# A change to a kernel

A Trainium2 kernel in raw Bass. Each change is traced through the code before it is run; then its result is given, and at the end why.

## The inputs

From the reference program:

~~~python
kernel_name = 'mk_sandwich_d4_jaxref_r8_18dee2'
~~~

The reference program's inputs, by name, type and shape:

~~~text
L0_attn_x: float32 [8, 256, 128]
L0_attn_qkv_w: float32 [128, 384]
L0_attn_qkv_b: float32 [384]
L0_attn_out_w: float32 [128, 128]
L0_attn_out_b: float32 [128]
L0_ffn_sg: float32 [352, 128]
L0_ffn_su: float32 [352, 128]
L0_ffn_sd: float32 [128, 352]
L0_ffn_rg: float32 [7, 352, 128]
L0_ffn_ru: float32 [7, 352, 128]
L0_ffn_rd: float32 [7, 128, 352]
L0_ffn_wr: float32 [7, 128]
L0_ffn_rb: float32 [7]
L1_attn_w_qkv: float32 [128, 384]
L1_attn_w_out: float32 [128, 128]
L1_attn_b_out: float32 [128]
L1_ffn_Wp1: float32 [128, 128]
L1_ffn_bp1: float32 [128]
L1_ffn_Wp2: float32 [128, 8]
L1_ffn_bp2: float32 [8]
L1_ffn_W1: float32 [8, 128, 256]
L1_ffn_b1: float32 [8, 256]
L1_ffn_W2: float32 [8, 256, 128]
L1_ffn_b2: float32 [8, 128]
L1_ffn_Wo: float32 [128, 128]
L1_ffn_bo: float32 [128]
L2_attn_Wq: float32 [128, 1024]
L2_attn_Wk: float32 [128, 256]
L2_attn_Wv: float32 [128, 256]
L2_attn_Wpost: float32 [1024, 128]
L2_ffn_Wp1: float32 [128, 128]
L2_ffn_bp1: float32 [128]
L2_ffn_Wp2: float32 [128, 8]
L2_ffn_bp2: float32 [8]
L2_ffn_W1: float32 [8, 128, 256]
L2_ffn_b1: float32 [8, 256]
L2_ffn_W2: float32 [8, 256, 128]
L2_ffn_b2: float32 [8, 128]
L2_ffn_Wo: float32 [128, 128]
L2_ffn_bo: float32 [128]
L3_attn_Wq: float32 [128, 128]
L3_attn_Wk: float32 [128, 128]
L3_attn_Wv: float32 [128, 128]
L3_attn_Wo: float32 [128, 128]
L3_ffn_centroid: float32 [8, 128]
L3_ffn_Wg: float32 [8, 128, 342]
L3_ffn_bg: float32 [8, 342]
L3_ffn_W1: float32 [8, 128, 342]
L3_ffn_b1: float32 [8, 342]
L3_ffn_W2: float32 [8, 342, 128]
L3_ffn_b2: float32 [8, 128]
~~~

## The kernel

This version passes the check below. Parts that the changes do not touch are left out, as marked.

~~~python
from contextlib import ExitStack
import numpy as np
import concourse.bass as bass
from concourse import mybir
F32 = mybir.dt.float32
F32R = mybir.dt.float32r
U32 = mybir.dt.uint32
I32 = mybir.dt.int32
BF16 = mybir.dt.bfloat16
ALU = mybir.AluOpType
ACT = mybir.ActivationFunctionType
AX = mybir.AxisListType.X
P = 128
SEQS = 8
SEQ = 256
T = SEQ // P
TILES = SEQS * T
NH = 16
NG = 4
HG = NH // NG
# ... lines 21 to 33 left out
class Signal:
# ... lines 35 to 38 left out
    def at(self, i, c, back=0):
# ... lines 40 to 101 left out
        self.ps = ctx.enter_context(nc.psum_tensor(f"{name}_banks", [P, 8, BANK], F32))
# ... lines 103 to 112 left out
class Norm:
# ... lines 114 to 123 left out
    def moments(self, nc, dve, chain, src):
        for j in range(self.n):
            last = nc.vector.bn_stats(self.stats[:, j, :], src(j))
        last.then_inc(chain.next(), 1)
        dve.wait_ge(chain.sem, chain.so_far())
        own_wait(dve, self.waited)
        for j in range(self.n):
            last = nc.vector.bn_aggr(self.mean_var[:, j, :], self.stats[:, j, :])
        last.then_inc(chain.next(), 1)
        dve.wait_ge(chain.sem, chain.so_far())
        nc.vector.tensor_scalar(self.var[:, :], self.mean_var[:, :, 1], EPS, None, ALU.add).then_inc(
            self.var_ready.sem, 1)
    def power(self, nc, pool, i, minus_half):
        pool.wait_ge(self.var_ready.sem, self.var_ready.at(i, 1))
# ... lines 138 to 142 left out
def add_normed(nc, dve, chain, norm, i, x, tile0, f):
    dve.wait_ge(norm.rstd_ready.sem, norm.rstd_ready.at(i, 1))
    for j in range(norm.n):
        last = norm.apply(nc, j, f[:, j, :], f[:, j, :])
    last.then_inc(chain.next(), 1)
    dve.wait_ge(chain.sem, chain.so_far())
    for j in range(norm.n):
        last = nc.vector.tensor_tensor(x[:, tile0 + j, :], x[:, tile0 + j, :], f[:, j, :], ALU.add)
# ... lines 151 to 158 left out
        eng.wait_ge(self.sem, self.n)
def attention8(nc, g, layer, key, prefetch=None, background=None):
    causal, rope = layer == 0, layer == 1
    HS = 3 if causal else 4
    S = 2 * HS
    SCALE = float(D8) ** -0.5
# ... lines 165 to 171 stand in the diff
        ps = st.ps
        at = columns(g.w[key], ATT8[layer])
        spread = st.sb("spread", [P, 16, P], F32R)
        if causal:
            masks = st.sb("masks", [P, 2, BANK], BF16)
            ident16 = st.sb("ident16", [P, P], BF16)
# ... lines 178 to 180 left out
        qk = st.sb("qk", [P, 2 * SEQ])
        rot = st.sb("rot", [P, 2 * SEQ])
        hi = st.sb("hi", [P, 2 * SEQ], F32R)
        lo = st.sb("lo", [P, 2 * SEQ], F32R)
        QT = [st.sb(f"QT{k}", [P, NG, SEQ], F32R) for k in range(3)]
        KT = [st.sb(f"KT{k}", [P, NG, SEQ], F32R) for k in range(3)]
        V = [st.sb(f"V{k}", [P, T, NH, COLS]) for k in range(4)]
        rowmax = [st.sb(f"rowmax{k}", [P, T, NH]) for k in range(2)]
        mrow = [st.sb(f"mrow{h}", [2 * NG, SEQ], F32R) for h in range(2)]
        probs = [st.sb(f"probs{h}", [P, HS, 2, BANK]) for h in range(2)]
        raw = st.sb("raw", [P, NG, SEQ])
        recip = st.sb("recip", [P, T, NH])
# ... lines 193 to 200 left out
        (in_var, in_rstd, y_ready, yT_ps, yT_ready, qk_ps, cos_ready, rot_ps, rot_ready, qk_ready, hi_ready, lo_ready, v_ps,
         v_ready, stack_ps, stack_ready) = (st.sem(n) for n in (
             "in_var", "in_rstd", "y_ready", "yT_ps", "yT_ready", "qk_ps", "cos_ready", "rot_ps", "rot_ready", "qk_ready",
             "hi_ready", "lo_ready", "v_ps", "v_ready", "stack_ps", "stack_ready"))
        (score_ps, rowmax_ready, max_ps, mrow_ready, sT_ps, exp_done, pv_done, raw_ready, picked, cx_ready, cxT_ps,
         cxT_ready, out_ps, f_ready, out_var, out_rstd, fn_ready, x_done) = (st.sem(n) for n in (
             "score_ps", "rowmax_ready", "max_ps", "mrow_ready", "sT_ps", "exp_done", "pv_done", "raw_ready", "picked",
             "cx_ready", "cxT_ps", "cxT_ready", "out_ps", "f_ready", "out_var", "out_rstd", "fn_ready", "x_done"))
        masked = st.sem("masked")
        mrow_placed = [st.sem(f"mrow_placed{h}") for h in range(2)]
        steps = Count(st.sem("dve_steps"))
        Q_HI, Q_LO, K_HI, K_LO = (4 * k for k in range(4))
        valid = range(SEQS)
        SLOTS = SEQS + 5
# ... lines 215 to 220 stand in the diff
            if causal:
                return i, h, {0: (0, 1), 1: (), 2: (2, 3)}[k]
            return i, h, (k,)
        @block.sync
        def _(sp):
            if prefetch:
                prefetch(sp)
            def place(i, h):
                sp.wait_ge(mrow_ready, 2 * i + h + 1)
                for jj in range(2):
                    r = 32 * (2 * pair(i, h) + jj) + ROWS
# ... lines 232 to 239 left out
        def _(pool):
            if causal:
# ... lines 242 to 245 left out
                v = probs[h][:, k, :, :].rearrange("p j (b q) -> p j b q", q=P if k == 2 else SEQ)[:, :, :, 0:P]
                n = v.shape[2]
                nc.gpsimd.affine_select(v, v, [[0, 2], [0, n], [1, P]], ALU.is_ge, zero, base=0,
                                        channel_multiplier=-1).then_inc(masked, 1)
            def step(s, u):
# ... lines 251 to 274 stand in the diff
                                            ALU.add).then_inc(x_done, 1)
            for s in range(SLOTS):
                for u in range(S):
                    step(s, u)
            pool.wait_ge(x_done, SEQS)
        @block.vector
        def _(dve):
            for k in range(4):
                nc.vector.memset(V[k][:, :, :, DV:COLS], 0.0)
                nc.vector.memset(V[k][:, :, :, D8:DV], 1.0).then_inc(constants, 1)
            dve.wait_ge(g.loaded["shared"], 48)
            if causal:
# ... lines 287 to 290 left out
            def moments(k, i, src, done):
                for j in range(T):
                    last = nc.vector.bn_stats(stats[k][:, i, j, :], src(j))
                steps.after(last)
                steps.wait(dve)
                own_wait(dve, st.dve_waited)
                for j in range(T):
                    last = nc.vector.bn_aggr(mv[k][:, i, j, :], stats[k][:, i, j, :])
                steps.after(last)
                steps.wait(dve)
                nc.vector.tensor_scalar(var[k][:, i, :], mv[k][:, i, :, 1], EPS, None, ALU.add).then_inc(done, 1)
            def maxima(i, u):
                h, k = u // HS, u % HS
                j = 2 * pair(i, h)
                dve.wait_ge(score_ps, S * i + u + 1)
                if u == 0 and i >= 2:
                    dve.wait_ge(max_ps, 2 * i - 2)
                rm = rowmax[i % 2].rearrange("p t (j b) -> p t j b", b=HG)
                if causal and k == 0:
                    o, src = rm[:, 0, j:j + 2, :], ps[:, 2:4, :].rearrange("p j (b k) -> p j b k", b=HG)
                else:
# ... lines 312 to 339 stand in the diff
                        dve.wait_ge(constants, 4)
                    if ip >= 4:
                        dve.wait_ge(pv_done, 4 * (ip - 3))
                    vb = at["vb"].rearrange("p (o h d) -> p o h d", o=1, h=NH).to_broadcast([P, T, NH, D8])
                    nc.vector.tensor_tensor(V[ip % 4][:, :, :, 0:D8],
                                            ps[:, 0, 0:SEQ].rearrange("p (t h d) -> p t h d", t=T, h=NH), vb,
                                            ALU.add).then_inc(v_ready, 1)
# ... lines 347 to 353 stand in the diff
                    if i0 >= 2:
                        dve.wait_ge(yT_ps, i0 - 1)
                    for j in range(T):
                        last = nc.vector.tensor_scalar(y[i0 % 2][:, j, :], x[:, i0 * T + j, :], mv["in"][:, i0, j, 0:1],
                                                       rstd["in"][:, i0, j:j + 1], ALU.subtract, ALU.mult)
                    last.then_inc(y_ready, 1)
                if u == DF and i4 in valid:
                    dve.wait_ge(out_rstd, i4 + 1)
                    for j in range(T):
                        last = nc.vector.tensor_scalar(f[i4 % 2][:, j, :], f[i4 % 2][:, j, :], mv["out"][:, i4, j, 0:1],
                                                       rstd["out"][:, i4, j:j + 1], ALU.subtract, ALU.mult)
                    last.then_inc(fn_ready, 1)
                if u == MP and i3 in valid:
                    dve.wait_ge(picked, i3 + 1)
                    c = ps[:, 7, 0:T * NH * DV].rearrange("p (t h d) -> p t h d", t=T, h=NH)
                    steps.after(nc.vector.reciprocal(recip[:, :, :], c[:, :, :, D8]))
                    steps.wait(dve)
                    if i3 >= 1:
                        dve.wait_ge(cxT_ps, i3)
                    nc.vector.tensor_tensor(cx.rearrange("p t (h d) -> p t h d", h=NH), c[:, :, :, 0:D8],
                                            recip.rearrange("p t (h o) -> p t h o", o=1).to_broadcast([P, T, NH, D8]),
                                            ALU.mult).then_inc(cx_ready, 1)
                if u == S - 1 and i3 in valid:
                    dve.wait_ge(out_ps, i3 + 1)
                    if i3 >= 2:
                        dve.wait_ge(x_done, i3 - 1)
# ... lines 380 to 385 stand in the diff
        def stacks(u):
            return {3: (0,), 4: (1, 2), 5: (3,)}.get(u, ()) if causal else {5: (0, 1), 6: (2, 3)}.get(u, ())
        @block.scalar
        def _(act):
            nc.scalar.preload_act_table(ACT.Exp)
            def to_sbuf(i, h, jj):
                m = 4 * i + 2 * h + jj
                act.wait_ge(pv_done, m + 1)
                if i >= 1:
                    act.wait_ge(picked, i)
                nc.scalar.activation(raw[:, 2 * pair(i, h) + jj, :], ps[:, 6, 0:SEQ], ACT.Copy).then_inc(raw_ready, 1)
# ... lines 397 to 402 left out
            def stacked(i, n):
# ... lines 404 to 406 left out
                act.wait_ge(stack_ps, 4 * i + n + 1)
                bank = ps[:, 1 - n % 2, :].rearrange("p (g t) -> p g t", g=2)
                g2 = 2 * (n % 2)
                if n < 2:
                    nc.scalar.activation(QT[i % 3][:, g2:g2 + 2, :], bank, ACT.Copy).then_inc(stack_ready, 1)
# ... lines 412 to 417 stand in the diff
                    act.wait_ge(mrow_placed[h], 32 * i)
                nc.scalar.activation(mrow[h][:, :], ps[0:2 * NG, h, 0:SEQ], ACT.Copy,
                                     scale=-1.0).then_inc(mrow_ready, 1)
            def step(s, u):
                ip, i1, i2, i3 = s - 1, s - 2, s - 3, s - 4
# ... lines 423 to 428 left out
                if u == 0 and ip in valid:
# ... lines 430 to 433 left out
                    nc.scalar.activation(yT[:, :], ps[:, 0, 0:SEQ], ACT.Copy).then_inc(yT_ready, 1)
                if u == 0 and i2 in valid:
                    row(i2, 1)
                if u == MV and ip in valid and rope:
                    act.wait_ge(v_ps, ip + 1)
                    if ip == 0:
                        act.wait_ge(constants, 4)
                    if ip >= 4:
                        act.wait_ge(pv_done, 4 * (ip - 3))
                    nc.scalar.activation(V[ip % 4][:, :, :, 0:D8],
# ... lines 444 to 454 stand in the diff
                    for n in stacks(u):
                        stacked(ip, n)
                if u == MO and i3 in valid:
                    act.wait_ge(cxT_ps, i3 + 1)
                    if i3 >= 1:
                        act.wait_ge(out_ps, i3)
                    nc.scalar.activation(cxT[:, :], ps[:, 7, 0:SEQ], ACT.Copy).then_inc(cxT_ready, 1)
# ... lines 462 to 465 left out
        def _(pe):
# ... lines 467 to 470 left out
            def scores(i1, i2, u):
# ... lines 472 to 485 left out
                for b in range(4):
# ... lines 487 to 500 left out
                    if i1 in valid:
                        q, kk = QT[i1 % 3], KT[i1 % 3]
                        t, gp = (1, k - 1) if causal else (k // 2, k % 2)
                        for x_ in range(2):
# ... lines 505 to 509 left out
                            elif b < 2:
                                last = mm(ps[:, 2 + x_, b * SEQ:(b + 1) * SEQ], q[rows, 2 * gp + b, t * P:(t + 1) * P],
                                          kk[rows, 2 * gp + b, :], start=not causal, stop=(not causal) or b == 1)
                        if b == (3 if causal and k == 0 else 1):
                            last.then_inc(score_ps, 1)
            def values(i, h, unit):
                jj, kt = unit // 2, unit % 2
                j = 2 * pair(i, h) + jj
                m = 4 * i + 2 * h + jj
                if kt == 0:
                    if causal:
# ... lines 521 to 524 left out
                    if m:
                        pe.wait_ge(raw_ready, m)
                for b in range(HG):
                    o = ps[b * COLS:(b + 1) * COLS, 6, :]
                    v = V[i % 4][:, kt, HG * j + b, :]
                    if causal and kt == 1:
                        last = mm(o[:, P:SEQ], v, probs[h][:, 2, jj, b * P:(b + 1) * P], start=False, stop=True)
                    else:
                        last = mm(o[:, 0:SEQ], v, probs[h][:, b // 2 + (0 if causal else 2 * kt), jj, (b % 2) * SEQ:(b % 2 + 1) * SEQ],
# ... lines 534 to 539 stand in the diff
                for t in range(T):
                    last = nc.tensor.transpose(ps[0:2 * NG, h, t * P:(t + 1) * P], rowmax[i % 2][:, t, HG * j:HG * j + 2 * HG],
                                               g.ident[:, :])
                last.then_inc(max_ps, 1)
            def step(s, u):
                ip, i1, i2, i3 = s - 1, s - 2, s - 3, s - 4
# ... lines 546 to 560 left out
                if u == 1 and ip in valid:
# ... lines 562 to 564 left out
                    for k in range(2):
                        last = mm(ps[:, 1, k * SEQ:(k + 1) * SEQ], at["wqk"][:, k * P:(k + 1) * P], yT[:, :],
                                  start=True, stop=True)
                    last.then_inc(qk_ps, 1)
                    for t in range(T):
                        last = mm(ps[:, 0, t * P:(t + 1) * P], yT[:, t * P:(t + 1) * P], at["wv"], start=True, stop=True)
                    last.then_inc(v_ps, 1)
                if u == 2 and ip in valid and rope:
                    pe.wait_ge(cos_ready, ip + 1)
                    for k in range(2):
                        last = mm(ps[:, 1, k * SEQ:(k + 1) * SEQ], at["wrot"][:, k * P:(k + 1) * P], yT[:, :],
                                  start=True, stop=True)
                    last.then_inc(rot_ps, 1)
# ... lines 578 to 602 stand in the diff
                            blk = 2 * (n % 2) + gg
                            o = ps[:, 1 - n % 2, gg * SEQ:(gg + 1) * SEQ]
                            mm(o, spread[:, m_hi + blk, :], hi[:, kq * SEQ:(kq + 1) * SEQ], start=True, stop=False)
                            last = mm(o, spread[:, m_lo + blk, :], lo[:, kq * SEQ:(kq + 1) * SEQ], start=False, stop=True)
                        last.then_inc(stack_ps, 1)
                if u == MO and i3 in valid:
                    pe.wait_ge(cx_ready, i3 + 1)
# ... lines 610 to 612 left out
                if u == MN and i3 in valid:
                    pe.wait_ge(cxT_ready, i3 + 1)
                    for t in range(T):
                        last = mm(ps[:, 7, SEQ + t * P:SEQ + (t + 1) * P], cxT[:, t * P:(t + 1) * P], at["wo"],
# ... lines 617 to 646 left out
MOE = {
# ... lines 648 to 697 left out
def experts(nc, g, layer, key, w, mix=None, bias=None, out=None):
# ... lines 699 to 708 left out
    with ExitStack() as ctx:
        st = Stage(nc, ctx, f"m{layer}")
        ps = st.ps
        at = columns(g.w[key], MOE[layer])
# ... lines 713 to 765 left out
            bias_hi, bias_lo = (st.sb(f"bias_{k}", [BIAS_ROWS, BIAS // BIAS_ROWS], F32R) for k in ("hi", "lo"))
# ... lines 767 to 784 left out
        (t_ps, y_hi_ready, y_lo_ready, gu_ps, gate_ready, h_ready, hT_ps, hT_hi_ready, hT_lo_ready, down_ps, second_ready,
         result_ready, sum_ready, f_ready, out_var, out_rstd, shift_ready, fn_ready, x_done, pe_waited) = (
# ... lines 787 to 814 left out
        bank = 4 if by_distance else 7
# ... lines 816 to 825 left out
        def raw(e):
# ... lines 827 to 863 left out
        def _(pool):
# ... lines 865 to 896 left out
            for kind, r, *t in events:
# ... lines 898 to 914 left out
                if kind == "combine":
                    if not by_distance:
                        pool.wait_ge(parts_loaded[r], 32)
                        a = parts[r]
                        nc.gpsimd.tensor_tensor(a[:, 0, :, :], a[:, 0, :, :], a[:, 1, :, :], ALU.add).then_inc(sum_ready, 1)
# ... lines 920 to 923 left out
        def _(dve):
            dve.wait_ge(loaded, 16)
            nc.vector.tensor_scalar(region[:, :], at["iota"], float(TOKENS), None, ALU.mult).then_inc(region_ready, 1)
            if by_distance:
                nc.vector.memset(ones_f[:, :], 1.0)
                nc.vector.tensor_tensor(c2[:, 0:NE], at["router"], at["router"], ALU.mult).then_inc(c2_ready, 1)
                nc.vector.tensor_scalar(c2[:, 2 * NE:3 * NE], at["router"], -2.0, None, ALU.mult).then_inc(c2_ready, 1)
# ... lines 931 to 940 left out
            def tables():
# ... lines 942 to 948 left out
                if by_distance:
                    dve.wait_ge(bias_high, 1)
                    nc.vector.tensor_tensor(bias_lo[:, :], bias_raw[:, :], bias_hi[:, :].bitcast(F32),
                                            ALU.subtract).then_inc(bias_low, 1)
            def moments(k, r, src, done):
                for j in range(RT):
                    last = nc.vector.bn_stats(stats[k][:, r * RT + j, :], src(j))
                steps.after(last)
                steps.wait(dve)
                own_wait(dve, st.dve_waited)
                for j in range(RT):
                    last = nc.vector.bn_aggr(mv[k][:, r * RT + j, :], stats[k][:, r * RT + j, :])
                steps.after(last)
                steps.wait(dve)
                nc.vector.tensor_scalar(var[k][:, tiles(r)], mv[k][:, tiles(r), 1], EPS, None, ALU.add).then_inc(done, 1)
# ... lines 964 to 966 left out
            def split(e):
                n = split_at[e]
                r = rows_of[2]
                dve.wait_ge(hi_ready, n)
# ... lines 971 to 974 left out
                nc.vector.tensor_tensor(down[0:r, 2, 1, :], raw_rest, down[0:r, 2, 0, :].bitcast(F32),
                                        ALU.subtract).then_inc(split_ready, 1)
# ... lines 977 to 1044 left out
            def gaps(r):
# ... lines 1046 to 1052 left out
                nc.vector.tensor_tensor(gap[k][:, :], best[:, :, 1], best[:, :, 0], ALU.subtract).then_inc(gap_ready, 1)
# ... lines 1054 to 1065 left out
            def share(r):
# ... lines 1067 to 1077 left out
                else:
                    nc.vector.tensor_scalar(yrow[0][:, tiles(r), P + 1], th[k][:, :], -0.5, 0.5, ALU.mult, ALU.add)
                    nc.vector.tensor_scalar(yrow[1][:, tiles(r), P + 1], th[k][:, :], 0.5, 0.5, ALU.mult,
                                            ALU.add).then_inc(share_ready, 1)
# ... lines 1082 to 1123 left out
            def low_y(i):
# ... lines 1125 to 1127 left out
                nc.vector.tensor_tensor(y_lo[i % 3][:, :], ps[:, 4, 0:P], y_hi[i % 3][:, :].bitcast(F32),
                                        ALU.subtract).then_inc(y_lo_ready, 1)
# ... lines 1130 to 1140 left out
            def low_hT(i):
# ... lines 1142 to 1144 left out
                nc.vector.tensor_tensor(hT_lo[i % 2][:, :, :], ps[:, 5, 0:FC * P].rearrange("p (c t) -> p c t", c=FC),
                                        hT_hi[i % 2][:, :, :].bitcast(F32), ALU.subtract).then_inc(hT_lo_ready, 1)
            def results(i):
                kind, b = work[i]
                o = ps[:, 6, 0:2 * P]
                if kind == "shared":
                    dve.wait_ge(second_ready, i + 1)
                    nc.vector.tensor_tensor(shared[:, b, :], o[:, 0:P], shared[:, b, :], ALU.add).then_inc(result_ready, 1)
                    return
                dve.wait_ge(second_ready, i + 1)
                if by_distance:
                    if b >= RB:
                        dve.wait_ge(result_sent[b % RB], 16 * (b // RB))
                    nc.vector.scalar_tensor_tensor(result[b % RB][:, :], o[:, 0:P], yb[b % YB][:, P + 1:P + 2],
                                                   second[i % 2][:, :], ALU.mult, ALU.add).then_inc(result_ready, 1)
                else:
                    nc.vector.tensor_tensor(result[b % RB][:, :], o[:, 0:P], result[b % RB][:, :], ALU.add).then_inc(
                        result_ready, 1)
            def combine(r):
                a = parts[r]
                if by_distance:
                    dve.wait_ge(parts_loaded[r], 32)
                    nc.vector.tensor_tensor(a[:, 0, :, :], a[:, 0, :, :], a[:, 1, :, :], ALU.add).then_inc(f_ready, 1)
                else:
# ... lines 1169 to 1171 left out
                    nc.vector.tensor_tensor(a[:, 0, :, :], a[:, 0, :, :], shared[:, tiles(r), :], ALU.add).then_inc(f_ready, 1)
                dve.wait_ge(f_ready, r + 1)
                moments("out", r, lambda j: a[:, 0, j, :], out_var)
            def residual(r):
                dve.wait_ge(fn_ready, r + 1)
                nc.vector.tensor_tensor(x[:, tiles(r), :], x[:, tiles(r), :], parts[r][:, 1, :, :], ALU.add).then_inc(x_done, 1)
            for n, (kind, r, *_) in enumerate(events):
# ... lines 1179 to 1191 left out
                if kind == "c_res":
                    dve.wait_ge(c_f_ready, r + 1)
                    nc.vector.tensor_tensor(x[:, tiles(r), :], x[:, tiles(r), :],
                                            cf[:, :].rearrange("p (t d) -> p t d", t=RT), ALU.add).then_inc(c_x_done, 1)
# ... lines 1196 to 1233 left out
        def _(act):
            nc.scalar.preload_act_table(ACT.Exp if by_distance else ACT.Silu)
            def split(e):
# ... lines 1237 to 1242 left out
                nc.scalar.activation(down[0:r, 2, 0, :], raw_rest, ACT.Copy).then_inc(hi_ready, 1)
# ... lines 1244 to 1249 left out
            def high_y(i):
# ... lines 1251 to 1253 left out
                nc.scalar.activation(y_hi[i % 3][:, :], ps[:, 4, 0:P], ACT.Copy).then_inc(y_hi_ready, 1)
# ... lines 1255 to 1259 left out
            def high_hT(i):
# ... lines 1261 to 1263 left out
                nc.scalar.activation(hT_hi[i % 2][:, :, :], ps[:, 5, 0:FC * P].rearrange("p (c t) -> p c t", c=FC),
                                     ACT.Copy).then_inc(hT_hi_ready, 1)
            def results(i):
# ... lines 1267 to 1269 left out
                if kind == "shared":
                    nc.scalar.activation(shared[:, b, :], o, ACT.Copy).then_inc(second_ready, 1)
                elif by_distance:
                    if i >= 2:
                        act.wait_ge(result_ready, i - 1)
                    nc.scalar.activation(second[i % 2][:, :], o, ACT.Copy, scale=yb[b % YB][:, P + 1:P + 2]).then_inc(
                        second_ready, 1)
                else:
                    if b >= RB:
                        act.wait_ge(result_sent[b % RB], 16 * (b // RB))
                    nc.scalar.activation(result[b % RB][:, :], o, ACT.Copy).then_inc(second_ready, 1)
            if by_distance:
                act.wait_ge(bias_loaded, 16)
                nc.scalar.activation(bias_hi[:, :], bias_raw[:, :], ACT.Copy).then_inc(bias_high, 1)
            for kind, r, *_ in events:
                if kind == "c_norm":
# ... lines 1286 to 1288 left out
                    nc.scalar.activation(cyT[:, :], ps[:, 0, :], ACT.Copy).then_inc(c_yT_ready, 1)
                if kind == "c_proj":
                    act.wait_ge(c_qk_ps, r + 1)
                    nc.scalar.activation(cqk[r % 2][:, :, :].rearrange("p (b t) c -> p b (t c)", b=2), ps[:, 2:4, :],
                                         ACT.Copy).then_inc(c_qk_ready, 1)
# ... lines 1294 to 1296 left out
                    nc.scalar.activation(cvT[r % 2][:, :], ps[:, 1, :], ACT.Copy).then_inc(c_v_ready, 1)
# ... lines 1298 to 1305 left out
                if kind == "c_zn":
# ... lines 1307 to 1309 left out
                    nc.scalar.activation(ccT[:, :], ps[:, 5, :], ACT.Copy).then_inc(c_cx_ready, 1)
# ... lines 1311 to 1315 left out
                if kind == "norm":
# ... lines 1317 to 1319 left out
                    nc.scalar.activation(yT[r % 2][:, :], ps[:, 7, :], ACT.Copy).then_inc(yT_ready, 1)
                    act.wait_ge(y_ready, r + 1)
                    nc.scalar.activation(yrow[1][:, tiles(r), 0:P], yrow[0][:, tiles(r), 0:P], ACT.Copy).then_inc(copied, 1)
# ... lines 1323 to 1346 left out
        def _(pe):
# ... lines 1348 to 1367 left out
            def channel_scores(r):
# ... lines 1369 to 1373 left out
                qk = cqk[r % 2]
# ... lines 1375 to 1536 left out
SEL = [("nav_w", P), ("nav_b", 1), ("choose_w", NE), ("choose_b", NE), ("wo", P), ("bo", P)]
SEL_EXPERT = [("w1", F_SEL), ("w2", F_SEL), ("b1", F_SEL // P), ("b2", 1)]
def columns(tensor, names):
    at, off = {}, 0
    for name, width in names:
        at[name] = tensor[:, off:off + width]
# ... lines 1543 to 1545 left out
def selected_ffn(nc, g, layer, key, experts_dram, load_next=None):
    x = g.x
    with ExitStack() as ctx:
        st = Stage(nc, ctx, f"f{layer}")
        ps = st.ps
        wb = g.w[key]
        at = columns(wb, SEL)
# ... lines 1553 to 1598 left out
        def _(pool):
# ... lines 1600 to 1603 left out
            def with_bias(i):
                pool.wait_ge(y_ready, i + 1)
                if i >= 2:
                    pool.wait_ge(f_ready, i - 1)
                nc.gpsimd.tensor_tensor(yb[i % 2][:, :, :], y[i % 3][:, :, :],
                                        bo[:, :].rearrange("p (o d) -> p o d", o=1).to_broadcast([P, T, P]),
                                        ALU.add).then_inc(yb_ready, 1)
# ... lines 1611 to 1619 left out
            for s in range(SEQS + 3):
# ... lines 1621 to 1624 left out
                if s - 1 in ahead:
                    i = s - 1
                    pool.wait_ge(out_var, i + 1)
                    nc.gpsimd.tensor_tensor(rstd["out"][:, i, :], var["out"][:, i, :], g.minus_half[:, 0:T],
                                            ALU.pow).then_inc(out_rstd, 1)
                if s - 2 in ahead:
                    i = s - 2
                    pool.wait_ge(t_ready, i + 1)
                    nc.gpsimd.tensor_tensor(x[:, T * i:T * i + T, :], x[:, T * i:T * i + T, :], t[i % 2][:, :, :],
                                            ALU.add).then_inc(x_done, 1)
            pool.wait_ge(x_done, SEQS)
        @block.vector
        def _(dve):
            dve.wait_ge(loaded, 16)
            nc.vector.tensor_scalar(bo[:, :], at["bo"], 0.3, None, ALU.mult).then_inc(bo_ready, 1)
            def moments(k, i, src, done):
                for j in range(T):
                    last = nc.vector.bn_stats(stats[k][:, i, j, :], src(j))
                steps.after(last)
                steps.wait(dve)
                own_wait(dve, st.dve_waited)
                for j in range(T):
                    last = nc.vector.bn_aggr(mv[k][:, i, j, :], stats[k][:, i, j, :])
                steps.after(last)
                steps.wait(dve)
                nc.vector.tensor_scalar(var[k][:, i, :], mv[k][:, i, :, 1], EPS, None, ALU.add).then_inc(done, 1)
# ... lines 1651 to 1669 left out
            nc.vector.tensor_scalar(last_var[:, :], last_mv[:, 1:2], EPS, None, ALU.add).then_inc(last_var_ready, 1)
# ... lines 1671 to 1684 left out
            for s in range(SEQS + 3):
# ... lines 1686 to 1689 left out
                if s - 1 in ahead:
# ... lines 1691 to 1695 left out
                    nc.vector.scalar_tensor_tensor(f[i % 2][:, :, :], ps[:, 6 + i % 2, 0:SEQ].rearrange("p (t d) -> p t d", t=T),
                                                   0.3, yb[i % 2][:, :, :], ALU.mult, ALU.add).then_inc(f_ready, 1)
                    dve.wait_ge(f_ready, i + 1)
# ... lines 1699 to 1705 left out
        def _(act):
            nc.scalar.preload_act_table(ACT.Gelu)
            act.wait_ge(loaded, 16)
            def to_sbuf(i):
# ... lines 1710 to 1712 left out
                nc.scalar.activation(yT[i % 2][:, :], ps[:, i % 2, 0:SEQ], ACT.Copy).then_inc(yT_ready, 1)
            act.wait_ge(y_lastT_ps, 1)
            nc.scalar.activation(y_lastT[:, :], ps[:, 6, 0:SEQS], ACT.Copy).then_inc(y_lastT_ready, 1)
            to_sbuf(0)
            act.wait_ge(nav_ps, 1)
            nc.scalar.activation(nav[:, :], ps[:, 7, 0:SEQS], ACT.Gelu, bias=at["nav_b"]).then_inc(nav_ready, 1)
# ... lines 1719 to 1746 left out
        def _(pe):
# ... lines 1748 to 1760 left out
            mm(ps[:, 7, 0:SEQS], at["nav_w"], y_lastT[:, :], start=True, stop=True).then_inc(nav_ps, 1)
            pe.wait_ge(nav_ready, 1)
            mm(ps[0:SEQS, 6, 0:NE], nav[:, :], at["choose_w"], start=True, stop=True).then_inc(logit_ps, 1)
            for s in range(SEQS + 1):
# ... lines 1765 to 1773 left out
                if s - 1 in ahead:
                    i = s - 1
                    pe.wait_ge(r_ready, i + 1)
                    if i >= 2:
                        pe.wait_ge(f_ready, i - 1)
# ... lines 1779 to 1792 left out
GQA = [("wq", NH * D64), ("wk", NG * P), ("wv", NG * D64), ("wpost", NH * D64)]
def grouped_attention(nc, g, key):
# ... lines 1795 to 1797 left out
    S = PAIRS
    x = g.x
    with ExitStack() as ctx:
        st = Stage(nc, ctx, "a2")
        ps = st.ps
        at = columns(g.w[key], GQA)
# ... lines 1804 to 1806 left out
        Q = {part: [st.sb(f"q_{part}{k}", [P, PAIRS, SEQ], F32R) for k in range(3)] for part in ("hi", "lo")}
        K = {part: [st.sb(f"k_{part}{k}", [P, NG, SEQ], F32R) for k in range(3)] for part in ("hi", "lo")}
# ... lines 1809 to 1816 left out
        both = [st.sb(f"both{k}", [P, 2, SEQ]) for k in range(4)]
# ... lines 1818 to 1829 left out
        (score_ps, rowmax_ready, max_ps, mrow_ready, sT_ps, exp_done, pv_ps, craw_ready, sums_ps, recip_ready, recip_out, factor_ready,
         cx_ready, out_ps, f_ready, out_var, out_rstd, fn_ready, x_done) = (st.sem(n) for n in (
# ... lines 1832 to 1836 left out
        valid = range(SEQS)
# ... lines 1838 to 1843 left out
        def _(sp):
# ... lines 1845 to 1853 left out
            def spread(i):
# ... lines 1855 to 1857 left out
                sp.wait_ge(recip_out, 16 * HG * (i + 1))
# ... lines 1859 to 1873 left out
        def _(pool):
            nc.gpsimd.memset(maxima[:, :, :, :].bitcast(F32), 0.0).then_inc(maxima_clear, 1)
            def key_halves(i, u):
# ... lines 1877 to 1881 left out
                nc.gpsimd.tensor_tensor(both[u % 4][:, :, :], p[:, :, 0, :], p[:, :, 1, :], ALU.add).then_inc(both_ready, 1)
            def step(s, u):
                i0, i4 = s, s - 5
                if s - 3 in valid:
                    key_halves(s - 3, u)
                if u == 1 and i0 in valid:
                    pool.wait_ge(in_var, i0 + 1)
                    nc.gpsimd.tensor_tensor(rstd["in"][:, i0, :], var["in"][:, i0, :], g.minus_half[:, 0:T],
                                            ALU.pow).then_inc(in_rstd, 1)
                if u == 2 and i4 in valid:
                    pool.wait_ge(out_var, i4 + 1)
                    nc.gpsimd.tensor_tensor(rstd["out"][:, i4, :], var["out"][:, i4, :], g.minus_half[:, 0:T],
                                            ALU.pow).then_inc(out_rstd, 1)
                if u == 4 and i4 in valid:
                    pool.wait_ge(fn_ready, i4 + 1)
                    nc.gpsimd.tensor_tensor(x[:, T * i4:T * i4 + T, :], x[:, T * i4:T * i4 + T, :], f[i4 % 2][:, :, :],
                                            ALU.add).then_inc(x_done, 1)
# ... lines 1899 to 1903 left out
        def _(dve):
# ... lines 1905 to 1913 left out
            def moments(k, i, src, done):
                for j in range(T):
                    last = nc.vector.bn_stats(stats[k][:, i, j, :], src(j))
                steps.after(last)
                steps.wait(dve)
                own_wait(dve, st.dve_waited)
                for j in range(T):
                    last = nc.vector.bn_aggr(mv[k][:, i, j, :], stats[k][:, i, j, :])
                steps.after(last)
                steps.wait(dve)
                nc.vector.tensor_scalar(var[k][:, i, :], mv[k][:, i, :, 1], EPS, None, ALU.add).then_inc(done, 1)
            def low_q(i, n):
# ... lines 1926 to 1929 left out
                nc.vector.tensor_tensor(Q["lo"][i % 3][:, 2 * n:2 * n + 2, :], halves(BANK_Q[n]), o,
                                        ALU.subtract).then_inc(q_lo, 1)
            def low_k(i, n):
                dve.wait_ge(k_hi, 2 * i + n + 1)
                o = K["hi"][i % 3][:, 2 * n:2 * n + 2, :].bitcast(F32)
                nc.vector.tensor_tensor(K["lo"][i % 3][:, 2 * n:2 * n + 2, :], halves(BANK_K[n]), o,
                                        ALU.subtract).then_inc(k_lo, 1)
            def normalised(i, n):
                if n == 0:
                    dve.wait_ge(factor_ready, 16 * HG * (i + 1))
# ... lines 1940 to 1942 left out
            def finished(s, u):
                ip, i3, i4 = s - 1, s - 4, s - 5
# ... lines 1945 to 1947 left out
                if u == 1 and i4 in valid:
# ... lines 1949 to 1951 left out
                    nc.vector.tensor_tensor(f[i4 % 2][:, :, :], ps[:, 1, 0:SEQ].rearrange("p (t d) -> p t d", t=T),
                                            y[i4 % 6][:, :, :], ALU.add).then_inc(f_ready, 1)
                    dve.wait_ge(f_ready, i4 + 1)
# ... lines 1955 to 1975 left out
            def step(s, u):
                i0, i1, i3, i4 = s, s - 2, s - 4, s - 5
# ... lines 1978 to 1987 left out
                if u == 1 and i3 in valid:
                    dve.wait_ge(sums_ps, NG * i3 + NG)
                    if i3 >= 1:
                        dve.wait_ge(recip_out, 16 * HG * i3)
                    nc.vector.reciprocal(recip[:, :], ps[:, 7, 0:SEQ]).then_inc(recip_ready, 1)
                if u == 2 and i0 in valid:
                    dve.wait_ge(in_rstd, i0 + 1)
                    if i0 >= 6:
                        dve.wait_ge(f_ready, i0 - 5)
# ... lines 1997 to 2010 left out
        def _(act):
            nc.scalar.preload_act_table(ACT.Exp)
            def high_q(i, n):
# ... lines 2014 to 2016 left out
                nc.scalar.activation(Q["hi"][i % 3][:, 2 * n:2 * n + 2, :], halves(BANK_Q[n]), ACT.Copy).then_inc(q_hi, 1)
            def high_k(i, n):
                act.wait_ge(k_ps, 2 * i + n + 1)
                nc.scalar.activation(K["hi"][i % 3][:, 2 * n:2 * n + 2, :], halves(BANK_K[n]), ACT.Copy).then_inc(k_hi, 1)
            def row(i, j):
# ... lines 2022 to 2026 left out
                nc.scalar.activation(mrow[j % 2][:, :], ps[0:HG, 0, 0:SEQ], ACT.Copy, scale=-1.0).then_inc(mrow_ready, 1)
            def finished(s, u):
                ip, i1, i2 = s - 1, s - 2, s - 3
                if u == 1 and ip in valid:
# ... lines 2031 to 2035 left out
                    nc.scalar.activation(yT[:, :], ps[:, 0, SEQ:2 * SEQ], ACT.Copy).then_inc(yT_ready, 1)
# ... lines 2037 to 2051 left out
            def to_sbuf(i, u):
# ... lines 2053 to 2055 left out
                nc.scalar.activation(craw[i % 2][:, u, :], ps[:, 6, 0:SEQ], ACT.Copy).then_inc(craw_ready, 1)
# ... lines 2057 to 2074 left out
        def _(pe):
# ... lines 2076 to 2158 left out
            def step(s, u):
                ip, i1, i2, i3, i4 = s - 1, s - 2, s - 3, s - 4, s - 5
# ... lines 2161 to 2255 left out
        g.spread, g.masks, g.pick = sb_early("spread"), sb_early("masks"), sb_early("pick")
# ... lines 2257 to 2303 left out
def packed(inputs):
# ... lines 2305 to 2320 left out
    pick = np.zeros((HG, 32, HG, D8 + 1), np.float32)
# ... lines 2322 to 2379 left out
~~~

## The check

Each version is built for the chip and then run in the instruction-level simulator with its race detector on. The run must end, and the outputs must be finite and agree with the reference within bounds. A version can fail by a data race, a semaphore race, a deadlock, NaN or inf, wrong values, a read of memory that it has not written, or a refusal by the build. The simulator fills memory that was never written with NaN and refuses most reads of bytes that still belong to an earlier tile.

## Change 1, to the kernel above

~~~diff
--- before.py
+++ after.py
@@ -165,7 +165,7 @@
     DV = D8 + 1
     COLS = 32
     MQ, MV, MP, MO, MN, MX = (1, 1, 3, 4, 5, 5) if causal else (1, 1, 4, 5, 6, 7)
-    DI, DY, DF, PO, PX = (2, 4, 5, 0, 5) if causal else (3, 6, 7, 0, 7)
+    DI, DY, DF, PX, AK = (0, 2, 2, 3, 2) if causal else (3, 6, 7, 7, 4)
     x = g.x
     with ExitStack() as ctx:
         st = Stage(nc, ctx, f"a{layer}")
@@ -215,6 +215,8 @@
         block = ctx.enter_context(nc.Block())
         def pair(i, h):
             return h ^ (i % 2)
+        def half(k):
+            return slice(k * SEQ, (k + 1) * SEQ)
         def values_at(s, u):
             i, h = (s - 3, 0) if u >= HS else (s - 4, 1)
             k = u % HS
@@ -251,24 +253,27 @@
                 i0, ip, i4 = s, s - 1, s - 5
                 if causal and s - 3 in valid:
                     mask(s - 3, u)
-                if u == PO and i4 in valid:
+                if u == 0 and i4 in valid:
                     pool.wait_ge(out_var, i4 + 1)
                     nc.gpsimd.tensor_tensor(rstd["out"][:, i4, :], var["out"][:, i4, :], g.minus_half[:, 0:T],
                                             ALU.pow).then_inc(out_rstd, 1)
-                if u == DI and i0 in valid:
+                if u == (1 if causal else DI) and i0 in valid:
                     pool.wait_ge(in_var, i0 + 1)
                     nc.gpsimd.tensor_tensor(rstd["in"][:, i0, :], var["in"][:, i0, :], g.minus_half[:, 0:T],
                                             ALU.pow).then_inc(in_rstd, 1)
                 if u == 2 and ip in valid and rope:
                     pool.wait_ge(rot_ready, ip + 1)
                     if ip >= 1:
-                        pool.wait_ge(lo_ready, ip)
-                    nc.gpsimd.tensor_tensor(qk[:, :], qk[:, :], rot[:, :], ALU.add).then_inc(qk_ready, 1)
+                        pool.wait_ge(lo_ready, 2 * ip)
+                    for k in range(2):
+                        nc.gpsimd.tensor_tensor(qk[:, half(k)], qk[:, half(k)], rot[:, half(k)], ALU.add).then_inc(qk_ready, 1)
                 if u == (3 if causal else 4) and ip in valid:
-                    pool.wait_ge(hi_ready, ip + 1)
                     if ip >= 1:
                         pool.wait_ge(stack_ps, 4 * ip)
-                    nc.gpsimd.tensor_tensor(lo[:, :], qk[:, :], hi[:, :].bitcast(F32), ALU.subtract).then_inc(lo_ready, 1)
+                    for k in range(2):
+                        pool.wait_ge(hi_ready, 2 * ip + k + 1)
+                        nc.gpsimd.tensor_tensor(lo[:, half(k)], qk[:, half(k)], hi[:, half(k)].bitcast(F32),
+                                                ALU.subtract).then_inc(lo_ready, 1)
                 if u == PX and i4 in valid:
                     pool.wait_ge(fn_ready, i4 + 1)
                     nc.gpsimd.tensor_tensor(x[:, T * i4:T * i4 + T, :], x[:, T * i4:T * i4 + T, :], f[i4 % 2][:, :, :],
@@ -312,28 +317,29 @@
                     t, b = (1, 2 * (k - 1)) if causal else (k // 2, 2 * (k % 2))
                     o, src = rm[:, t, j:j + 2, b:b + 2], ps[:, 2:4, :].rearrange("p j (b k) -> p j b k", b=2)
                 nc.vector.reduce_max(o, src, AX).then_inc(rowmax_ready, 1)
+            def moments_out(i):
+                dve.wait_ge(f_ready, i + 1)
+                moments("out", i, lambda j: f[i % 2][:, j, :], out_var)
             def step(s, u):
                 i0, ip, i1, i3, i4 = s, s - 1, s - 2, s - 4, s - 5
                 if i1 in valid:
                     maxima(i1, u)
-                if u == 0 and i4 in valid:
-                    dve.wait_ge(f_ready, i4 + 1)
-                    moments("out", i4, lambda j: f[i4 % 2][:, j, :], out_var)
+                if u == 0 and i4 in valid and not causal:
+                    moments_out(i4)
                 if u == DI and i0 in valid:
                     moments("in", i0, lambda j: x[:, i0 * T + j, :], in_var)
                 if u == MQ and ip in valid:
                     dve.wait_ge(qk_ps, ip + 1)
                     if ip >= 1:
-                        dve.wait_ge(lo_ready, ip)
+                        dve.wait_ge(lo_ready, 2 * ip)
                     if rope:
                         nc.vector.tensor_tensor(qk[:, :], ps[:, 1, :], at["cos"], ALU.mult).then_inc(cos_ready, 1)
                     else:
                         if ip >= 1:
-                            dve.wait_ge(hi_ready, ip)
+                            dve.wait_ge(hi_ready, 2 * ip)
                         for k in range(2):
-                            last = nc.vector.tensor_scalar(qk[:, k * SEQ:(k + 1) * SEQ], ps[:, 1, k * SEQ:(k + 1) * SEQ],
-                                                           at["qkb"][:, k:k + 1], None, ALU.add)
-                        last.then_inc(qk_ready, 1)
+                            nc.vector.tensor_scalar(qk[:, half(k)], ps[:, 1, half(k)], at["qkb"][:, k:k + 1], None,
+                                                    ALU.add).then_inc(qk_ready, 1)
                 if u == MV and ip in valid and causal:
                     dve.wait_ge(v_ps, ip + 1)
                     if ip == 0:
@@ -347,7 +353,7 @@
                 if u == MQ + 1 and ip in valid and rope:
                     dve.wait_ge(rot_ps, ip + 1)
                     if ip >= 1:
-                        dve.wait_ge(qk_ready, ip)
+                        dve.wait_ge(qk_ready, 2 * ip)
                     nc.vector.tensor_tensor(rot[:, :], ps[:, 1, :], at["sin"], ALU.mult).then_inc(rot_ready, 1)
                 if u == DY and i0 in valid:
                     dve.wait_ge(in_rstd, i0 + 1)
@@ -380,6 +386,8 @@
                     ob = at["ob"].rearrange("p (o d) -> p o d", o=1).to_broadcast([P, T, P])
                     nc.vector.tensor_tensor(f[i3 % 2][:, :, :], ps[:, 7, SEQ:2 * SEQ].rearrange("p (t d) -> p t d", t=T), ob,
                                             ALU.add).then_inc(f_ready, 1)
+                    if causal:
+                        moments_out(i3)
             for s in range(SLOTS):
                 for u in range(S):
                     step(s, u)
@@ -412,6 +420,12 @@
                 else:
                     nc.scalar.activation(KT[i % 3][:, g2:g2 + 2, :], bank, ACT.Identity,
                                          bias=g.ones_rows[:, :]).then_inc(stack_ready, 1)
+            def high(i, k):
+                act.wait_ge(qk_ready, 2 * i + k + 1)
+                if i >= 1:
+                    act.wait_ge(stack_ps, 4 * i)
+                    act.wait_ge(lo_ready, 2 * i)
+                nc.scalar.activation(hi[:, half(k)], qk[:, half(k)], ACT.Copy).then_inc(hi_ready, 1)
             def row(i, h):
                 act.wait_ge(max_ps, 2 * i + h + 1)
                 if i >= 1:
@@ -444,11 +458,9 @@
                                          ps[:, 0, 0:SEQ].rearrange("p (t h d) -> p t h d", t=T, h=NH),
                                          ACT.Copy).then_inc(v_ready, 1)
                 if u == (2 if causal else 3) and ip in valid:
-                    act.wait_ge(qk_ready, ip + 1)
-                    if ip >= 1:
-                        act.wait_ge(stack_ps, 4 * ip)
-                        act.wait_ge(lo_ready, ip)
-                    nc.scalar.activation(hi[:, :], qk[:, :], ACT.Copy).then_inc(hi_ready, 1)
+                    high(ip, 0)
+                if u == AK and ip in valid:
+                    high(ip, 1)
                 if u == HS and i1 in valid:
                     row(i1, 0)
                 if ip in valid:
@@ -534,6 +546,15 @@
                                   start=kt == 0, stop=kt == T - 1)
                 if kt == T - 1:
                     last.then_inc(pv_done, 1)
+            def pick(i, h):
+                pe.wait_ge(raw_ready, 4 * i + 2 * h + 2)
+                if h == 0 and i >= 1:
+                    pe.wait_ge(f_ready, i)
+                for j in (2 * pair(i, h), 2 * pair(i, h) + 1):
+                    for t in range(T):
+                        o = (t * NH + HG * j) * DV
+                        last = mm(ps[:, 7, o:o + HG * DV], raw[:, j, t * P:(t + 1) * P], g.pick[:, :], start=True, stop=True)
+                return last
             def row_maxima(i, h):
                 pe.wait_ge(rowmax_ready, S * i + (h + 1) * HS)
                 j = 2 * pair(i, h)
@@ -578,25 +599,22 @@
                 if u == HS and i1 in valid:
                     pe.wait_ge(v_ready, min(ip + 1, SEQS))
                     row_maxima(i1, 0)
+                if u == MP - 1 and i3 in valid:
+                    pick(i3, 0)
                 if u == MP and i3 in valid:
-                    pe.wait_ge(raw_ready, 4 * i3 + 4)
-                    if i3 >= 1:
-                        pe.wait_ge(f_ready, i3)
-                    for j in range(NG):
-                        for t in range(T):
-                            o = (t * NH + HG * j) * DV
-                            last = mm(ps[:, 7, o:o + HG * DV], raw[:, j, t * P:(t + 1) * P], g.pick[:, :], start=True, stop=True)
-                    last.then_inc(picked, 1)
+                    pick(i3, 1).then_inc(picked, 1)
                 if ip in valid:
                     for n in stacks(u):
+                        if n % 2 == 0:
+                            pe.wait_ge(hi_ready, 2 * ip + n // 2 + 1)
+                            pe.wait_ge(lo_ready, 2 * ip + n // 2 + 1)
                         if n == 0:
-                            pe.wait_ge(hi_ready, ip + 1)
-                            pe.wait_ge(lo_ready, ip + 1)
-                        elif n == 1:
+                            pe.wait_ge(qk_ready, 2 * ip + 2)
+                        if n == 1:
                             pe.wait_ge(v_ready, ip + 1)
                             if i1 in valid:
                                 pe.wait_ge(mrow_ready, 2 * i1 + 1)
-                        else:
+                        if n >= 2:
                             pe.wait_ge(stack_ready, 4 * ip + n - 1)
                         kq, m_hi, m_lo = n // 2, (Q_HI, K_HI)[n // 2], (Q_LO, K_LO)[n // 2]
                         for gg in range(2):
~~~

### Trace

1. The hunks, in order.
 - Constants: causal DI, DY, DF, PX, AK become 0, 2, 2, 3, 2. Rope keeps 3, 6, 7, 7 and gets AK=4. PO goes.
 - `half(k)` is a 256-column slice.
 - Pool: `out_rstd` at u=0; causal `in_rstd` at u=1; the rope `qk` add and `lo` are cut in halves, with two increments each.
 - DVE: `moments_out`, causal at the end of u=S-1, rope at u=0; waits on `lo_ready`, `hi_ready`, `qk_ready` are doubled; the causal `qk` write gives two increments.
 - ACT: `high(i, k)`, one `hi` half each.
 - PE: `pick(i, h)` on bank 7 at MP-1 and MP; the stack waits are per half, with a new `qk_ready` wait.

2. Counts of `qk_ready`. Causal DVE gives two per sequence, rope Pool gives two through `for k in range(2)`. After sequence i the value is 2i+2, at the end 16. `high(i,k)` waits 2i+k+1: 1 and 2 for i=0, 9 and 10 for i=4, 15 and 16 for i=7. DVE's `rot` rewrite waits `2 * ip`, so both adds of the previous sequence have read `rot`. The increments all come from one engine per layer, so no wait can be met by a different producer. `hi_ready` and `lo_ready` follow the same pattern.

3. Is `qk` overwritten early? Causal DVE at ip=3 waits `lo_ready` 6 and `hi_ready` 6, which is both halves of sequences 0 to 2. Rope waits `lo_ready` 6; each `lo` half waited on its `hi_ready`, so ACT's read is covered. Pool's rope add reads `qk` after `rot_ready` at ip+1, and `rot` follows the cos product on DVE, a strict FIFO queue. Pool's `lo` half reads Pool's own add through `hi_ready`, which ACT gave after `qk_ready`, so the cores of GpSimd are also ordered by a semaphore.

4. Are `hi` and `lo` overwritten while PE reads them? `high` waits `stack_ps` 4i and `lo_ready` 2i before either half; Pool waits `stack_ps` 4·ip before both. For i=2 that is 8, all four stacks of sequences 0 and 1. Within a sequence, n=0 and n=1 use kq=0, columns 0:256, while half 1 may still be written at 256:512. These bytes are disjoint.

5. Stack waits. n=0 waits `hi_ready`, `lo_ready` at 2ip+1; n=2 waits 2ip+2. n=1 reads the half already waited for at n=0, and n=3 that of n=2. Bank 1 is written by n=0. Could DVE still be reading bank 1, half 1, for the second causal `tensor_scalar`? `hi_ready` 2ip+1 alone would permit it, but `pe.wait_ge(qk_ready, 2 * ip + 2)` closes it. In rope, that count implies `rot_ready`, so DVE's whole bank-1 read is over. n=1 takes bank 0 and keeps `v_ready` and `mrow_ready` 2·i1+1. n=2 waits `stack_ready` 4ip+1 (bank 1 evacuated after n=0), n=3 waits 4ip+2 (bank 0 after n=1). The change from `elif` to `if` leaves these values intact.

6. `pick`. In causal, values of (i,0) run in slot i+3 at u=3..5, and of (i,1) in slot i+4 at u=0..2. `pick(i,0)` runs at slot i+4, u=2. `raw_ready` is m+1 with m=4i+2h+jj, so 4i+2 means jj=0,1 of h=0 have landed, exactly j = 2·pair(i,0) and the next. For i=1, pair is 1, so j=2,3 and the wait is 6. `pick(i,1)` waits 8 and reads j=0,1. During `pick(i,0)` ACT may still write `raw` for h=1, jj=1, one of the other two j. The overwrite by sequence i+1 waits `picked` i+1; the increment is on the last matmul of `pick(i,1)`, and matmuls complete in order per the Trainium skill's TensorE page, so it covers h=0.

7. Bank 7. The picks cover columns 0:288 (2·16·9), crossing into the out columns 256:512. Could DVE still read `f` of i-1 there? `if h == 0 and i >= 1: pe.wait_ge(f_ready, i)` closes that, and h=1 follows on the same queue. ACT's `cxT` copy of i-1 preceded the out matmuls through `cxT_ready`. Between the two picks neither DVE nor ACT reads bank 7: DVE's read waits `picked`. Each pick has `start=True, stop=True`, so clearing the bank's bits under the PSUM page's rule loses no open sum; the data stay.

8. Causal `moments_out` at u=5 of slot i+4. DVE writes `f`, increments `f_ready`, waits i+1, takes statistics into per-sequence `stats`, `mv`, `var`, and increments `out_var`. Pool at slot i+5, u=0 waits `out_var` i+1; DVE at u=2 waits `out_rstd` i+1, rewrites `f` in place, the `bn_stats` readers having been waited through `steps`. Pool adds at u=3 on `fn_ready`. The buffer is reused at slot i+6, u=5, behind `x_done` i+1. First trip: `f` of 0 at s=4, x at s=5. Last: `f` of 7 at s=11, x at s=12, the final slot of 13.

9. Input side, causal. DVE `moments("in")` at u=0, Pool `in_rstd` at u=1, DVE `y` at u=2 behind `in_rstd` i0+1. `y[i0 % 2]` waits `yT_ps` i0-1, sequence i0-2, whose transposes belong to slot s-1. `x` tiles i0 and i4 differ.

10. Is there a cycle? DVE u=2 waits Pool u=0 and u=1. Pool's u≤1 work waits masks' exp results; the exact `exp_done` wait lies in left-out lines. Those scores need maxima no later than u=1, and DVE's maxima precede the moved work in each step. Pool u=3 waits ACT u=2 and DVE u=2. PE's early pick needs `f_ready` from the previous slot and `raw_ready` 4i+2, already needed by values m=4i+2. Rope ACT at u=4 does `high(ip,1)` before `row`; it needs only Pool's u=2 adds and earlier stacks, while PE uses half 1 at u=6. No cycle appears.

11. Unprinted PE lines around the `yT` transposes and before the qk matmuls may hold waits; they cannot be judged here. New operands are SBUF slices on Pool, and PSUM halves only on DVE, which can read them.

12. Weighing: every halved count balances and every moved read has its producer earlier. The riskiest access is the stack n=0 write to bank 1 against DVE's second-half read, closed by `pe.wait_ge(qk_ready, 2 * ip + 2)`. The forecast is a pass.

Verdict before the run: it passes the check (chance of passing: 88 in 100).

### Result

The version passed the check. It also gave the right result on a Trainium2 chip.

## Why change 1 passed

A near version failed with a data race:

~~~text
PsumBankConflict: PSUM bank conflict (core 0): PE WRITE(a0_banks) and the earlier DVE READ(a0_banks) both use PSUM bank 1, partitions 0-31, and nothing orders them: the earlier instruction is DVE instruction #29 and engine PE is only synchronized with DVE instructions through #28.
[cut]
~~~

From that version to this one:

~~~diff
--- before.py
+++ after.py
@@ -609,4 +609,6 @@
                             pe.wait_ge(hi_ready, 2 * ip + n // 2 + 1)
                             pe.wait_ge(lo_ready, 2 * ip + n // 2 + 1)
+                        if n == 0:
+                            pe.wait_ge(qk_ready, 2 * ip + 2)
                         if n == 1:
                             pe.wait_ge(v_ready, ip + 1)
~~~

The easiest place to break is the n=0 causal stack of sequence 0. For later sequences PE has already waited `v_ready` ip+1 at u=3 (`if u == HS and i1 in valid`), and DVE gives that increment after both `qk` reads; at ip=0, i1 is not valid and that wait is skipped. DVE now fills `qk` in two halves, each reading bank 1 through `ps[:, 1, half(k)]` and incrementing `qk_ready`.

ACT's `high(ip, 0)` waits only for 2ip+1. The chain through `hi_ready` and `lo_ready` at 2ip+1 therefore proves that only DVE's first read is over. PE's n=0 stack then writes bank 1, since `ps[:, 1 - n % 2, ...]` gives 1. `pe.wait_ge(qk_ready, 2 * ip + 2)` makes PE wait for the second read as well.

The near version differs in that wait alone. Its message names a PE write and an earlier DVE read of `a0_banks` in bank 1, with DVE instruction #29 unordered and PE synchronized only through #28. In the printed causal code only the two `tensor_scalar` calls read bank 1 on DVE, so the pair is the second of them and the n=0 stack matmul.

The deciding rule, from the message and the PSUM page, is that accesses of two engines to one bank and quadrant need an order. Disjoint columns do not help.

Rope was covered already: Pool's `rot_ready` wait stands before both adds, so even the first half implies that DVE's read of the rotated values is done. The old code gave one increment after both causal reads, which protected the bank.

The trace in hindsight. The forecast was right, and step 5 decided it: it found that `hi_ready` 2ip+1 alone would permit the overlap and named the line that closes it, as the near version's message confirms. Step 10 is false in "it needs only Pool's u=2 adds and earlier stacks": `high` also has `act.wait_ge(lo_ready, 2 * i)`, which for half 1 is the previous sequences' count and adds no cycle. Steps 2 to 4 and 6 to 8 recount correctly, among them columns 0:288 in bank 7 and `raw_ready` 6 and 8 for i=1. Step 10 rested partly on left-out mask and score waits, step 9 on the unprinted `yT` transposes, and step 11 left PE lines open. The pass settles these for the simulator, and the chip run gave the right result.

To carry over. When one producer step that reads a PSUM bank is split into halves with separate increments, check that the next engine to write that bank waits for the last half's count, even if its operands need only the first.
